# A change to a kernel

A Trainium2 kernel in raw Bass. Each change is traced through the code before it is run; then its result is given, and at the end why.

## The inputs

From the reference program:

~~~python
kernel_name = 'mk_seq_postln_d2_jaxref_r8_6c1e16'
~~~

The reference program's inputs, by name, type and shape:

~~~text
L0_attn_x: float32 [4, 512, 512]
L0_attn_A_log: float32 [512, 16]
L0_attn_D: float32 [512]
L0_attn_x_proj_w: float32 [48, 512]
L0_attn_dt_proj_w: float32 [512, 16]
L0_attn_dt_proj_b: float32 [512]
L0_ffn_router_w: float32 [512, 16]
L0_ffn_router_b: float32 [16]
L0_ffn_router_bias: float32 [16]
L0_ffn_ew1: float32 [16, 512, 128]
L0_ffn_eb1: float32 [16, 128]
L0_ffn_ew2: float32 [16, 512, 128]
L0_ffn_eb2: float32 [16, 128]
L0_ffn_ew3: float32 [16, 128, 512]
L0_ffn_eb3: float32 [16, 512]
L0_ffn_sw1: float32 [512, 256]
L0_ffn_sb1: float32 [256]
L0_ffn_sw2: float32 [512, 256]
L0_ffn_sb2: float32 [256]
L0_ffn_sw3: float32 [256, 512]
L0_ffn_sb3: float32 [512]
L1_attn_w_q: float32 [512, 512]
L1_attn_w_k: float32 [512, 512]
L1_attn_w_v: float32 [512, 512]
L1_attn_w_o: float32 [512, 512]
L1_ffn_w1: float32 [1792, 512]
L1_ffn_w1_scale: float32 [14, 4]
L1_ffn_w3: float32 [1792, 512]
L1_ffn_w3_scale: float32 [14, 4]
L1_ffn_w2: float32 [512, 1792]
L1_ffn_w2_scale: float32 [4, 14]
~~~

## The kernel

This version passes the check below. Parts that the changes do not touch are left out, as marked.

~~~python
from contextlib import ExitStack
import numpy as np
import concourse.bass as bass
from concourse import mybir
F32 = mybir.dt.float32
F32R = mybir.dt.float32r
ALU = mybir.AluOpType
ACT = mybir.ActivationFunctionType
AX = mybir.AxisListType
P = 128
BATCH, SEQ, DIM = 4, 512, 512
TOK = BATCH * SEQ
KC = DIM // P
TILES = TOK // P
NB = 512
BLOCKS = TOK // NB
PER_BLOCK = NB // P
STATE, RANK = 16, 16
EXPERTS, GROUPS, INTER = 16, 4, 128
MLPS = EXPERTS + 2
TOP = 2
# ... lines 22 to 25 left out
HEADS, DK = 32, 16
GHEADS = P // DK
UNITS = BATCH * KC
VPAD = 32
# ... lines 30 to 33 left out
FP8_MAX = 448.0
BIG = 3.0e38
class Chain:
    def __init__(self, eng, sem):
        self.eng, self.sem, self.base, self.n = eng, sem, 0, 0
    def step(self, ins):
        ins.then_inc(self.sem, 1)
        self.n += 1
    def settle(self):
        self.eng.wait_ge(self.sem, self.base + self.n)
    def enter(self, i, per):
        self.start, self.per = self.base + self.n, per
        self.base, self.n = self.start + i * per, 0
    def leave(self, times):
        assert self.n == self.per, (self.n, self.per)
        self.base, self.n = self.start + times * self.per, 0
# ... lines 50 to 67 left out
    def sem(name):
        sems.append(ctx.enter_context(nc.semaphore(f"{tag}_{name}")))
        return sems[-1]
# ... lines 71 to 74 left out
class Ahead:
    def __init__(self, nc, ctx, tag):
        sb, _, sem = scoped(nc, ctx, tag)
        self.raw = sb("raw", [P, KC * DIM])
        self.hi, self.lo = sb("hi", [P, KC * DIM], F32R), sb("lo", [P, KC * DIM], F32R)
        self.landed, self.hi_ready, self.lo_ready = sem("landed"), sem("hi_ready"), sem("lo_ready")
# ... lines 81 to 83 left out
    def split(self, pool):
        pool.wait_ge(self.landed, 16)
        pool.tensor_scalar(self.hi[:], self.raw[:], 1.0, 0.0, ALU.mult, ALU.add).then_inc(self.hi_ready, 1)
        pool.wait_ge(self.hi_ready, 1)
        pool.tensor_tensor(self.lo[:], self.raw[:], self.hi[:].bitcast(F32), ALU.subtract).then_inc(self.lo_ready, 1)
# ... lines 89 to 92 left out
def ssm_inputs(nc, a, g):
    with ExitStack() as ctx:
        sb, ps, sem = scoped(nc, ctx, "pre", reused=True)
# ... lines 96 to 104 left out
        pos = g.X[:].rearrange("p (b c) t -> p b c t", c=KC)
        rest = sb("rest", [P, KC, NB])
        rows = [ps(f"rows{k}", [P, NB]) for k in range(2)]
# ... lines 108 to 141 left out
        def _(pe):
            def project_rows(b):
# ... lines 144 to 146 left out
                for c in range(KC):
                    mm = pe.matmul(rows[b % 2][0:2 * GAP + STATE, :], wx[:, c, :], g.XT[:, c, b * NB:(b + 1) * NB],
# ... lines 149 to 163 left out
        def _(act):
            act.wait_ge(loaded, 112)
            nc.scalar.activation(g.A[:], alog[:], ACT.Exp).then_inc(a_ready, 1)
            def copy_rows(b):
# ... lines 168 to 170 left out
                nc.scalar.activation(dtin[:, b % 2, :], rows[b % 2][0:RANK, :], ACT.Copy).then_inc(rows_copied, 1)
                if b >= 2:
                    act.wait_ge(b_stored[b % 2], 16 * (b // 2))
                nc.scalar.activation(brow[:, b % 2, :], rows[b % 2][GAP:GAP + STATE, :], ACT.Copy).then_inc(rows_copied, 1)
                nc.scalar.activation(g.CT[:, b * NB:(b + 1) * NB], rows[b % 2][2 * GAP:2 * GAP + STATE, :],
                                     ACT.Copy).then_inc(rows_copied, 1)
            copy_rows(0)
            for b in range(BATCH):
# ... lines 179 to 187 left out
                nc.scalar.activation(e[:, s], e[:, s], ACT.Exp, scale=-1.0).then_inc(e_ready, 1)
# ... lines 189 to 191 left out
        def _(dve):
# ... lines 193 to 195 left out
            nc.vector.tensor_scalar(g.A[:], g.A[:], -1.0, None, ALU.mult).then_inc(a_ready, 1)
# ... lines 197 to 202 left out
            for b in range(BATCH):
# ... lines 204 to 210 left out
                nc.vector.scalar_tensor_tensor(out=ln[:, s], in0=rest[:], scalar=0.0, in1=ln[:, s], op0=ALU.is_gt,
                                               op1=ALU.mult).then_inc(masked, 1)
                dve.wait_ge(masked, b + 1)
                nc.vector.tensor_tensor(rest[:], e[:, s], rest[:], ALU.subtract).then_inc(rest_ready, 1)
# ... lines 215 to 219 left out
        def _(pool):
# ... lines 221 to 229 left out
            for b in range(BATCH):
                cols = slice(b * NB, (b + 1) * NB)
                pool.wait_ge(sum_ready, b + 1)
                pool.wait_ge(rest_ready, b + 1)
                nc.gpsimd.tensor_tensor(g.DT[:, :, cols], pos[:, b], rest[:], ALU.add).then_inc(dt_ready, 1)
                pool.wait_ge(dt_ready, b + 1)
                nc.gpsimd.tensor_tensor(g.U[:, :, cols], g.DT[:, :, cols], g.XT[:, :, cols], ALU.mult).then_inc(u_ready, 1)
def ssm_scan(nc, a, g):
    with ExitStack() as ctx:
        sb, ps, sem = scoped(nc, ctx, "scan", reused=True)
        RING = 4
        STEPS = STATE * KC
        bbc = sb("bbc", [P, RING, NB])
# ... lines 243 to 249 left out
        b_in = [sem(f"b_in{k}") for k in range(RING)]
# ... lines 251 to 258 left out
        def _(sp):
            with sp.Fori(0, BATCH) as b:
                for n in range(STATE):
                    sp.wait_ge(dbx_ready, b * STEPS + KC * (n - RING + 1) + dbx_0)
                    sp.dma_start(bbc[:, n % RING, :], g.brow_dram[n, b].partition_broadcast(P)).then_inc(b_in[n % RING], 16)
        @block.gpsimd
        def _(pool):
            pool.sem_inc(dbx_ready, dbx_0)
            with pool.Fori(0, BATCH) as b:
                for n in range(STATE):
                    pool.wait_ge(b_in[n % RING], b * (16 * STATE // RING) + 16 * (n // RING + 1))
                    wait_apart(pool, h_ready, b * STEPS + KC * (n - 1) + h_0)
                    for c in range(KC):
                        i = n * KC + c
                        nc.gpsimd.tensor_tensor(dbx[:, i % (2 * KC), :], g.U[:, c, bass.ts(b, NB)], bbc[:, n % RING, :],
                                                ALU.mult).then_inc(dbx_ready, 1)
        @block.scalar
        def _(act):
            with act.Fori(0, BATCH) as b:
                for n in range(STATE):
                    for c in range(KC):
                        i = n * KC + c
                        wait_apart(act, h_ready, b * STEPS + i - 1 + h_0)
                        nc.scalar.activation(da[:, i % 2, :], g.DT[:, c, bass.ts(b, NB)], ACT.Exp,
                                             scale=g.A[:, c, n:n + 1]).then_inc(da_ready, 1)
        @block.vector
        def _(dve):
# ... lines 286 to 288 left out
            def weigh(b, i):
# ... lines 290 to 292 left out
                nc.vector.tensor_tensor(hc[:, i % 2, :], cbc[:, (i // KC) % 2, :], h[:, i % HRING, :],
                                        ALU.mult).then_inc(hc_ready, 1)
            with dve.Fori(0, BATCH) as b:
                for i in range(STEPS):
# ... lines 297 to 299 left out
                    nc.vector.tensor_tensor_scan(h[:, i % HRING, :], da[:, i % 2, :], dbx[:, i % (2 * KC), :], 0.0,
                                                 ALU.mult, ALU.add).then_inc(h_ready, 1)
                    if i:
                        weigh(b, i - 1)
                weigh(b, STEPS - 1)
                for c in range(KC):
                    dve.wait_ge(y_used_hc, b * STEPS + STEPS - KC + c + 1 + y_used_0)
                    xs = g.XT[:, c, bass.ts(b, NB)]
                    nc.vector.scalar_tensor_tensor(out=xs, in0=xs, scalar=g.D1[:, c:c + 1], in1=y[:, c, :],
                                                   op0=ALU.mult, op1=ALU.add).then_inc(y_read, 1)
        @block.tensor
        def _(pe):
            pe.sem_inc(y_used_hc, y_used_0)
            with pe.Fori(0, BATCH) as b:
                for n in range(STATE + 1):
                    if n < STATE:
                        wait_apart(pe, hc_ready, b * STEPS + KC * (n - 1) + hc_0)
                        pe.matmul(cbc[:, n % 2, :], g.sel[:, n, :], g.CT[:, bass.ts(b, NB)], start=True,
                                  stop=True).then_inc(c_ready, 1)
                    if n == 0:
                        continue
                    for c in range(KC):
                        m = n - 1
                        i = m * KC + c
                        if m == 0:
                            pe.wait_ge(y_read, b * KC + c + 1)
                        pe.wait_ge(hc_ready, b * STEPS + i + 1 + hc_0)
                        mm = pe.matmul(y[:, c, :], g.ident[:], hc[:, i % 2, :], start=(m == 0), stop=(m == STATE - 1))
                        mm.then_inc(y_used_hc, 1)
def normalise(nc, g, tag, by_feature, out=None, quantise=False, gather=False, ahead=None):
    with ExitStack() as ctx:
        sb, ps, sem = scoped(nc, ctx, tag, reused=by_feature)
        stats = sb("stats", [P, TILES, 6])
        mv = sb("mv", [P, TILES, 2])
        std = sb("std", [P, TILES])
        rstd = sb("rstd", [P, TILES])
        eps = sb("eps", [P, 1])
        if quantise:
            amax, scale, inv = (sb(n, [P, TILES, KC]) for n in ("amax", "scale", "inv"))
            xq = sb("xq", [P, 2, DIM])
# ... lines 340 to 359 stand in the diff
            def _(pool):
                for t in range(TILES):
                    if t >= GRING:
                        pool.wait_ge(added, TOP * (t - GRING + 1))
                    for k in range(TOP):
                        nc.gpsimd.indirect_dma_start(rows[:, t % GRING, k, :], None, g.sorted_y,
                                                     bass.IndirectOffsetOnAxis(g.at[:, k, t:t + 1], 0)
                                                     ).then_inc(gathered[t % GRING], 16)
                ahead[1](pool)
        elif ahead:
            @block.gpsimd
            def _(pool):
                ahead[1](pool)
        @block.tensor
        def _(pe):
            def turn_in(t):
                if t >= RING:
                    pe.wait_ge(x_ready, t - RING + 1)
                for c in range(KC):
                    mm = pe.transpose(pr[t % RING][:, c * P:(c + 1) * P], g.XT[:, c, t * P:(t + 1) * P], g.ident[:])
                mm.then_inc(turned, 1)
            if by_feature:
                for t in range(RING - 1):
                    turn_in(t)
            for t in range(TILES + 1):
                if by_feature and 0 < t <= TILES - RING + 1:
# ... lines 386 to 392 stand in the diff
                        cols = slice(c * P, (c + 1) * P)
                        mm = pe.transpose(pt[m % 2][:, c, :], xq[:, m % 2, cols] if quantise else g.X[:, m, cols],
                                          g.ident[:])
# ... lines 396 to 465 stand in the diff
        def _(sp):
            if ahead:
                ahead[0](sp)
            if out is not None:
                rows = out.rearrange("(t p) d -> p t d", p=P)
                for t in range(0, TILES, 2):
                    sp.wait_ge(x_ready, t + 2)
                    sp.dma_start(rows[:, t:t + 2, :], g.X[:, t:t + 2, :]).then_inc(stored, 16)
                sp.wait_ge(stored, 16 * TILES // 2)
def route_and_share(nc, a, g):
    with ExitStack() as ctx:
        sb, ps, sem = scoped(nc, ctx, "route", reused=True)
        QUARTER = P // BLOCKS
        rpad = sb("rpad", [P, KC, QUARTER])
        lgT = sb("lgT", [P, NB])
        rb = sb("rb", [P, EXPERTS])
        rbias = sb("rbias", [P, EXPERTS])
        order = sb("order", [P, EXPERTS])
        b3 = sb("b3", [P, DIM])
        taken = 0
        def spare(shape):
            nonlocal taken
            n = int(np.prod(shape[1:]))
            flat = g.sums[0:shape[0], taken:taken + n]
            taken += n
            names = [f"a{k}" for k in range(len(shape) - 1)]
            return flat.rearrange(f"p ({' '.join(names)}) -> p {' '.join(names)}", **dict(zip(names, shape[1:])))
        full = [P, TILES, EXPERTS]
        grouped = [P, TILES, GROUPS]
        lg, lg2, ex, pr_, sc = (spare(full) for _ in ("lg", "lg2", "ex", "pr", "sc"))
        ms, ms2, ms3, eq, key, e1, e2, esum = (spare(full) for _ in ("ms", "ms2", "ms3", "eq", "key", "e1", "e2", "es"))
        gm, gm2, geq, gkey, g1, g2, keep, low = (spare(grouped) for _ in
                                                 ("gm", "gm2", "geq", "gkey", "g1", "g2", "keep", "low"))
        one, two, three_ = (sb(n, [P, TILES]) for n in ("one", "two", "three"))
        gT = sb("gT", [P, TOK])
        upper, ones = sb("upper", [P, P]), sb("ones", [P, P])
        steps, before, tile_no = spare([P, TILES]), spare([P, EXPERTS, EXPERTS]), spare([P, SORTED])
        held, start, end = (sb(n, [P, EXPERTS]) for n in ("held", "start", "end"))
# ... lines 504 to 508 left out
        at = spare([P, TOP, TILES])
# ... lines 510 to 515 left out
        py = [ps(f"py{k}", [P, DIM]) for k in range(PER_BLOCK)]
# ... lines 517 to 522 left out
        turned, gate_ready, dve_chain, scattered = sem("turned"), sem("gate_ready"), sem("dve_chain"), sem("scattered")
# ... lines 524 to 542 left out
        def _(pool):
# ... lines 544 to 549 left out
            for s in range(2):
                pool.wait_ge(g.shared_in[s], 16)
                nc.gpsimd.tensor_scalar(g.wh[s][:], g.raw[s][:, 0:WN], 1.0, 0.0, ALU.mult, ALU.add).then_inc(consts, 1)
                pool.wait_ge(consts, 3 + s)
                nc.gpsimd.tensor_tensor(g.wl[s][:], g.raw[s][:, 0:WN], g.wh[s][:].bitcast(F32),
                                        ALU.subtract).then_inc(g.shared_split, 1)
            nc.gpsimd.memset(gT[:], 0.0).then_inc(pads, 1)
            pool.wait_ge(placed, 1)
            for t in range(TILES):
                for k in range(TOP):
                    nc.gpsimd.indirect_dma_start(g.sorted_x, bass.IndirectOffsetOnAxis(g.at[:, k, t:t + 1], 0),
                                                 g.X[:, t, :], None).then_inc(scattered, 16)
            pool.wait_ge(scattered, 16 * TOP * TILES)
        @block.tensor
        def _(pe):
            def up(q):
                e, tb = q // BLOCKS, q % BLOCKS
                cols = slice(tb * NB, (tb + 1) * NB)
# ... lines 568 to 570 left out
                for out, at, ready in ((pg, 0, g_ready), (pu, KC * INTER, u_ready)):
                    for c in range(KC):
                        w = slice(at + c * INTER, at + (c + 1) * INTER)
                        mm = three(pe, out[q % 2][:], g.wh[e][:, w], g.wl[e][:, w], g.XH[:, c, cols],
                                   g.XL[:, c, cols], c == 0, c == KC - 1)
                    mm.then_inc(ready, 1)
            def down(q):
                e = q // BLOCKS
                pe.wait_ge(hl_ready, q + 1)
                for j in range(PER_BLOCK):
                    cols = slice(j * P, (j + 1) * P)
# ... lines 582 to 586 left out
                    three(pe, py[j][:], hh[:, q % 2, cols], hl[:, q % 2, cols], g.wh[e][:, WUP:], g.wl[e][:, WUP:],
                          e == 1, True).then_inc(y_ready, 1)
            pe.wait_ge(loaded, 144)
            for n in range(2 * KC):
                c, x = n // 2, (g.XH, g.XL)[n % 2]
# ... lines 592 to 606 left out
            for b in range(BLOCKS):
# ... lines 608 to 612 left out
                mm.then_inc(turned, 1)
# ... lines 614 to 621 left out
        def _(act):
            act.wait_ge(logits_T, 1)
            nc.scalar.activation(lgT[:], plT, ACT.Copy).then_inc(copied_T, 1)
            act.wait_ge(dve_chain, 1 + BLOCKS + 2)
            nc.scalar.activation(ex[:], lg2[:], ACT.Exp).then_inc(exped, 1)
            act.wait_ge(pads, 3)
            for b in range(BLOCKS):
                act.wait_ge(turned, b + 1)
                nc.scalar.activation(gT[0:MLPS, b * NB:(b + 1) * NB], py[b][0:MLPS, :], ACT.Copy).then_inc(gate_ready, 1)
            for q in range(STEPS):
# ... lines 632 to 639 left out
                nc.scalar.activation(hh[:, q % 2, :], h[:, q % 2, :], ACT.Copy).then_inc(hh_ready, 1)
        @block.vector
        def _(dve):
            own = Chain(dve, dve_chain)
            def along(x, n):
                return x.unsqueeze(2).to_broadcast([P, TILES, n])
            def do(ins):
                own.step(ins)
                own.settle()
            def pick(sel, v, n, eq_, key_):
                do(nc.vector.tensor_reduce(one[:], v, AX.X, ALU.max))
                do(nc.vector.tensor_tensor(eq_, v, along(one[:], n), ALU.is_equal))
                do(nc.vector.tensor_tensor(key_, eq_, order[:, 0:n].unsqueeze(1).to_broadcast([P, TILES, n]), ALU.mult))
                do(nc.vector.tensor_reduce(two[:], key_, AX.X, ALU.max))
# ... lines 654 to 659 left out
            own.step(nc.vector.memset(g.gate[:, EXPERTS:MLPS, :], 1.0))
            dve.wait_ge(logits, 1)
            for b in range(BLOCKS):
                ins = nc.vector.tensor_tensor(lg[:, b * PER_BLOCK:(b + 1) * PER_BLOCK, :], pl[:, :, b, 0:EXPERTS],
                                              rb[:].unsqueeze(1).to_broadcast([P, PER_BLOCK, EXPERTS]), ALU.add)
                if b < BLOCKS - 1:
                    own.step(ins)
            do(ins)
            do(nc.vector.tensor_reduce(three_[:], lg[:], AX.X, ALU.max))
            do(nc.vector.tensor_tensor(lg2[:], lg[:], along(three_[:], EXPERTS), ALU.subtract))
            dve.wait_ge(exped, 1)
            do(nc.vector.tensor_reduce(one[:], ex[:], AX.X, ALU.add))
            do(nc.vector.reciprocal(two[:], one[:]))
            do(nc.vector.tensor_tensor(pr_[:], ex[:], along(two[:], EXPERTS), ALU.mult))
            do(nc.vector.tensor_tensor(sc[:], pr_[:], rbias[:].unsqueeze(1).to_broadcast(full), ALU.add))
            do(nc.vector.tensor_reduce(gm[:].rearrange("p t g -> p (t g)"), by_group(sc), AX.X, ALU.max))
            pick(g1[:], gm[:], GROUPS, geq[:], gkey[:])
            do(nc.vector.scalar_tensor_tensor(out=gm2[:], in0=g1[:], scalar=-BIG, in1=gm[:], op0=ALU.mult, op1=ALU.add))
            pick(g2[:], gm2[:], GROUPS, geq[:], gkey[:])
            do(nc.vector.tensor_tensor(keep[:], g1[:], g2[:], ALU.add))
            do(nc.vector.tensor_scalar(low[:], keep[:], -1.0, BIG, ALU.add, ALU.mult))
            do(nc.vector.tensor_tensor(by_group(ms), by_group(sc), per_group(keep), ALU.mult))
            do(nc.vector.tensor_tensor(by_group(ms2), by_group(ms), per_group(low), ALU.add))
            pick(e1[:], ms2[:], EXPERTS, eq[:], key[:])
            do(nc.vector.scalar_tensor_tensor(out=ms3[:], in0=e1[:], scalar=-BIG / 2, in1=ms2[:], op0=ALU.mult,
# ... lines 685 to 689 left out
            nc.vector.tensor_tensor(g.gate[:, 0:EXPERTS, :].rearrange("p e t -> p t e"), esum[:], sc[:],
                                    ALU.mult).then_inc(gated, 1)
            for k, e in enumerate((e1, e2)):
                do(nc.vector.tensor_tensor(chosen[:], e[:], sc[:], ALU.mult))
                do(nc.vector.tensor_reduce(g.weight[:, k, :], chosen[:], AX.X, ALU.add))
            dve.wait_ge(ranked, 1)
            do(nc.vector.tensor_tensor_scan(until[:].rearrange("p e t -> p (e t)"), inner[:].rearrange("p e t -> p (e t)"),
                                            total.rearrange("p e t -> p (e t)"), 0.0, ALU.mult, ALU.add))
            do(nc.vector.tensor_tensor(at_row[:], until[:], total, ALU.subtract))
# ... lines 699 to 701 left out
            do(nc.vector.tensor_reduce(held[:], over[:], AX.X, ALU.add))
            do(nc.vector.tensor_tensor(early[:], before[:], held[:].unsqueeze(1).to_broadcast([P, EXPERTS, EXPERTS]),
                                       ALU.mult))
            do(nc.vector.tensor_reduce(start[:], early[:], AX.X, ALU.add))
            do(nc.vector.tensor_tensor(end[:], start[:], held[:], ALU.add))
            do(nc.vector.tensor_scalar(start[:], start[:], float(P), None, ALU.mult))
            do(nc.vector.tensor_tensor(place[:], at_row[:].rearrange("p e t -> p t e"), start[:].unsqueeze(1).to_broadcast(full), ALU.add))
            for k, e in enumerate((e1, e2)):
                do(nc.vector.tensor_tensor(chosen[:], e[:], place[:], ALU.mult))
                do(nc.vector.tensor_reduce(at[:, k, :], chosen[:], AX.X, ALU.add))
            own.settle()
# ... lines 713 to 715 left out
            do(nc.vector.tensor_reduce(owner[:], past[:], AX.X, ALU.add))
            do(nc.vector.tensor_scalar(g.owner[:], owner[:], EXPERTS - 1.0, None, ALU.min))
            def hidden(q):
# ... lines 719 to 722 left out
                nc.vector.scalar_tensor_tensor(out=h[:, q % 2, :], in0=pu[q % 2][:], scalar=g.raw[q // BLOCKS][:, WN + 1:WN + 2],
                                               in1=silu[:, q % 2, :], op0=ALU.add, op1=ALU.mult).then_inc(h_ready, 1)
                dve.wait_ge(hh_ready, q + 1)
                nc.vector.tensor_tensor(hl[:, q % 2, :], h[:, q % 2, :], hh[:, q % 2, :].bitcast(F32),
                                        ALU.subtract).then_inc(hl_ready, 1)
            def add(q):
                for j in range(PER_BLOCK):
# ... lines 730 to 733 left out
                    base = g.X if q < BLOCKS else g.Y
                    nc.vector.tensor_tensor(g.Y[:, t, :], py[j][:], base[:, t, :], ALU.add).then_inc(y_added, 1)
# ... lines 736 to 740 left out
def sorted_experts(nc, a, g):
    with ExitStack() as ctx:
        sb, ps, sem = scoped(nc, ctx, "exp", reused=True)
# ... lines 744 to 750 left out
        pt = [ps(f"pt{k}", [P, KC, P]) for k in range(2)]
        pgu = [[ps(f"p{n}{k}", [P, NB]) for n in "gu"] for k in range(2)]
        py = [ps(f"py{k}", [P, DIM]) for k in range(2)]
# ... lines 754 to 757 left out
        x_turned, xl_ready, u_ready, h_ready = sem("x_turned"), sem("xl_ready"), sem("u_ready"), sem("h_ready")
        up_lo, down_lo, y_ready, y_copied = sem("up_lo"), sem("down_lo"), sem("y_ready"), sem("y_copied")
        AHEAD = TURN
        block = ctx.enter_context(nc.Block())
        def steps(eng, stages):
            for n in range(TURN):
                for lag, do in stages:
                    if n >= lag:
                        do(n - lag, n - lag)
            with eng.Fori(1, SORTED // TURN) as i:
                for n in range(TURN):
                    for lag, do in stages:
                        do(i * TURN + (n - lag), (n - lag) % TURN)
            for n in range(max(lag for lag, _ in stages)):
# ... lines 772 to 775 left out
        def _(sp):
            def load_x(j, s):
                sp.wait_ge(x_turned, j - TURN + 1 + AHEAD)
# ... lines 779 to 788 left out
            def store_y(j, s):
                sp.wait_ge(y_copied, j + 1 + AHEAD)
# ... lines 791 to 798 left out
        def _(pool):
# ... lines 800 to 805 left out
            def down_weights_lo(j, s):
                pool.wait_ge(down_hi, j + 1)
                wait_apart(pool, y_ready, j - 1 + AHEAD)
                nc.gpsimd.tensor_tensor(g.wl[s % 2][:, WUP:WN], raw[s][:, WUP:WN], g.wh[s % 2][:, WUP:WN].bitcast(F32),
                                        ALU.subtract).then_inc(down_lo, 1)
            steps(pool, [(0, up_weights_hi), (1, down_weights_lo)])
        @block.tensor
        def _(pe):
            pe.sem_inc(x_turned, AHEAD)
            pe.sem_inc(u_ready, AHEAD)
            pe.sem_inc(y_ready, AHEAD)
            def turn(j, s):
# ... lines 818 to 821 left out
                mm.then_inc(x_turned, 1)
# ... lines 823 to 833 left out
            def down(j, s):
# ... lines 835 to 837 left out
                pe.wait_ge(y_copied, j - 1 + AHEAD)
# ... lines 839 to 842 left out
        def _(act):
            act.sem_inc(y_copied, AHEAD)
            def y_copy(j, s):
                act.wait_ge(y_ready, j + 1 + AHEAD)
                wait_apart(act, y_stored[s % 2], (j - s % 2) * 8 + 16)
                nc.scalar.activation(y[s % 2][:], py[s % 2][:], ACT.Copy).then_inc(y_copied, 1)
            def x_hi(j, s):
                act.wait_ge(x_turned, j + 1 + AHEAD)
                act.wait_ge(u_ready, j - 1 + AHEAD)
                nc.scalar.activation(xh[s % 2][:], pt[s % 2][:], ACT.Copy).then_inc(xh_ready, 1)
            def down_weights_hi(j, s):
                act.wait_ge(w_in[s], (j - s) * (16 // TURN) + 16)
                act.wait_ge(y_ready, j - 1 + AHEAD)
                nc.scalar.activation(g.wh[s % 2][:, WUP:WN], raw[s][:, WUP:WN], ACT.Copy).then_inc(down_hi, 1)
# ... lines 857 to 861 left out
            def h_hi(j, s):
                act.wait_ge(h_ready, j + 1 + AHEAD)
                act.wait_ge(y_ready, j - 1 + AHEAD)
                nc.scalar.activation(hh[s % 2][:], h[s % 2][:], ACT.Copy).then_inc(hh_ready, 1)
            steps(act, [(3, y_copy), (0, x_hi), (1, down_weights_hi), (1, gate), (1, h_hi)])
        @block.vector
        def _(dve):
# ... lines 869 to 871 left out
            def x_lo(j, s):
                dve.wait_ge(xh_ready, j + 1)
                nc.vector.tensor_tensor(xl[s % 2][:], pt[s % 2][:], xh[s % 2][:].bitcast(F32),
                                        ALU.subtract).then_inc(xl_ready, 1)
            def up_weights_lo(j, s):
                dve.wait_ge(up_hi, j + 1)
                nc.vector.tensor_tensor(g.wl[s % 2][:, 0:WUP], raw[s][:, 0:WUP], g.wh[s % 2][:, 0:WUP].bitcast(F32),
                                        ALU.subtract).then_inc(up_lo, 1)
            def hidden(j, s):
                dve.wait_ge(u_ready, j + 1 + AHEAD)
                dve.wait_ge(s_ready, j + 1)
                nc.vector.scalar_tensor_tensor(out=h[s % 2][:], in0=pgu[s % 2][1][:, 0:P], scalar=raw[s][:, WN + 1:WN + 2],
                                               in1=silu[s % 2][:], op0=ALU.add, op1=ALU.mult).then_inc(h_ready, 1)
            def h_lo(j, s):
                dve.wait_ge(hh_ready, j + 1)
                nc.vector.tensor_tensor(hl[s % 2][:], h[s % 2][:], hh[s % 2][:].bitcast(F32),
                                        ALU.subtract).then_inc(hl_ready, 1)
            steps(dve, [(0, x_lo), (0, up_weights_lo), (1, hidden), (1, h_lo)])
def project(nc, a, g):
    with ExitStack() as ctx:
        sb, ps, sem = scoped(nc, ctx, "proj")
# ... lines 893 to 901 left out
        hi_ready, lo_ready, v_ready = sem("hi_ready"), sem("lo_ready"), sem("v_ready")
# ... lines 903 to 906 left out
        def _(sp):
# ... lines 908 to 910 left out
            for q in range(QK):
                which, unit = q // (KC * BLOCKS), (q % BLOCKS) * KC + (q // BLOCKS) % KC
                sp.wait_ge(hi_ready, q + 1)
# ... lines 914 to 923 left out
        def _(pool):
# ... lines 925 to 927 left out
            for k in (1, 2):
                pool.wait_ge(w_in[k], 16)
                nc.gpsimd.tensor_scalar(wh[k][:], raw[k], 1.0, 0.0, ALU.mult, ALU.add).then_inc(w_hi, 1)
                pool.wait_ge(w_hi, k)
                nc.gpsimd.tensor_tensor(wl[k][:], raw[k], wh[k][:].bitcast(F32), ALU.subtract).then_inc(w_split, 1)
        @block.tensor
        def _(pe):
# ... lines 935 to 950 left out
            for t in range(TILES):
                bank_free(QK + t)
                for c in range(KC):
                    w = slice(c * DIM, (c + 1) * DIM)
                    cols = slice(t * P, (t + 1) * P)
# ... lines 956 to 959 left out
        def _(act):
            for q in range(QK):
# ... lines 962 to 964 left out
                nc.scalar.activation(hi[:, q % 2, :], po[q % 4][:], ACT.Copy).then_inc(hi_ready, 1)
            act.wait_ge(pads, 2)
            for t in range(TILES):
# ... lines 968 to 970 left out
                nc.scalar.activation(v[:, t % 2, :, 0:DK], po[t % 4][:].rearrange("p (h d) -> p h d", d=DK),
                                     ACT.Copy).then_inc(v_ready, 1)
        @block.vector
        def _(dve):
            for q in range(QK):
                dve.wait_ge(hi_ready, q + 1)
                nc.vector.tensor_tensor(lo[:, q % 2, :], po[q % 4][:], hi[:, q % 2, :].bitcast(F32),
                                        ALU.subtract).then_inc(lo_ready, 1)
def attend(nc, a, g):
    with ExitStack() as ctx:
        sb, ps, sem = scoped(nc, ctx, "att")
        SET = 4
        SETS = HEADS // SET
        RING = 4
# ... lines 985 to 987 left out
        MROW = 96
# ... lines 989 to 1001 left out
        loaded = [sem(f"loaded{k}") for k in range(RING)]
        v_in = [sem(f"v_in{k}") for k in range(RING)]
        m_in = [sem(f"m_in{k}") for k in range(RING)]
        q_pads, k_pads, first_ready, second_ready, max_turned = sem("q_pads"), sem("k_pads"), sem("first_ready"), sem("second_ready"), sem("max_turned")
        mh_ready, ml_ready, dve_chain = sem("mh_ready"), sem("ml_ready"), sem("dve_chain")
        exp_done, exp_0 = sem("exp_done"), 2
        pv_done, pv_0 = sem("pv_done"), RING * STEPS
# ... lines 1009 to 1014 left out
        def load(sp, b, w):
            slot = w % RING
            sp.wait_ge(pv_done, PER_B * b + STEPS * (w - RING) + STEPS + pv_0)
# ... lines 1018 to 1023 left out
            cols = slice(SET * VPAD * (w % SETS), SET * VPAD * (w % SETS + 1))
            sp.dma_start(v[slot][:], g.v_dram[bass.ds((b + w // SETS) * STEPS, STEPS), :, cols].rearrange("t p c -> p t c")
                         ).then_inc(v_in[slot], 16)
        def load_max(sp, b, w):
            sp.wait_ge(ml_ready, SETS * b + w + 1)
            for r, src in ((0, mh), (1, ml)):
                rows = slice(MROW + r * SET, MROW + (r + 1) * SET)
                sp.dma_start(qs[w % RING][rows, :, :].bitcast(F32),
                             src[w % 2][:].bitcast(F32).unsqueeze(1).to_broadcast([SET, SET, NB])
                             ).then_inc(m_in[w % RING], 16)
# ... lines 1034 to 1050 left out
        def _(pool):
            for k in range(RING):
                nc.gpsimd.memset(ks[k][64:P, :, :].bitcast(F32), 0.0).then_inc(k_pads, 1)
                pool.wait_ge(k_pads, 3 * k + 1)
                rows = ks[k][MROW:MROW + 2 * SET, :, :]
# ... lines 1056 to 1061 left out
        def _(pe):
# ... lines 1063 to 1065 left out
            def first(b, step, item):
                w, n = step // STEPS, (step % STEPS) * 4 + item
                head, qt = n // 4, n % 4
                if n == 0:
# ... lines 1070 to 1072 left out
                    pe.wait_ge(loaded[w % RING], 128 * (SETS // RING) * b + 128 * (w // RING + 1))
                m = 4 * step + item
                pe.wait_ge(max_done, 4 * PER_B * b + m - 1 + max_0)
                pe.matmul(p_first[m % 2][:], qs[w % RING][0:MROW, head, qt * P:(qt + 1) * P],
                          ks[w % RING][0:MROW, head, :], start=True, stop=True).then_inc(first_ready, 1)
# ... lines 1078 to 1084 left out
            def second(b, step, pair):
                s, kt = step // STEPS, step % STEPS
                if kt == 0 and pair == 0:
                    pe.wait_ge(m_in[s % RING], 32 * (SETS // RING) * b + 32 * (s // RING + 1))
# ... lines 1089 to 1093 left out
            def weigh(b, step):
                s, kt = step // STEPS, step % STEPS
                if kt == 0:
                    pe.wait_ge(v_in[s % RING], 16 * (SETS // RING) * b + 16 * (s // RING + 1))
# ... lines 1098 to 1144 left out
        def _(act):
            act.sem_inc(exp_done, exp_0)
            act.sem_inc(o_copied, copied_0)
            def exps(b, step, pair):
# ... lines 1149 to 1151 left out
                nc.scalar.activation(prob[step % 2][:, js, :], p_second[:, js, :], ACT.Exp,
                                     scale=DK ** -0.5).then_inc(exp_done, 1)
            def high_max(b, w):
                act.wait_ge(turned_m, SETS * b + w + 1 + turned_0)
                nc.scalar.activation(mh[w % 2][:], p_turn[0:SET, :], ACT.Copy, scale=-1.0).then_inc(mh_ready, 1)
            def copy_out(b, s):
                act.wait_ge(pv_done, PER_B * b + STEPS * (s + 1) + pv_0)
                act.wait_ge(o_turned, SETS * b + s - 1 + o_turned_0)
                nc.scalar.activation(o_sb[s % 2][:], p_out[:], ACT.Copy).then_inc(o_copied, 1)
# ... lines 1161 to 1176 left out
        def _(dve):
# ... lines 1178 to 1188 left out
            def low_max(b, w):
                dve.wait_ge(mh_ready, SETS * b + w + 1)
                nc.vector.scalar_tensor_tensor(out=ml[w % 2][:], in0=p_turn[0:SET, :], scalar=-1.0,
                                               in1=mh[w % 2][:].bitcast(F32), op0=ALU.mult,
                                               op1=ALU.subtract).then_inc(ml_ready, 1)
            def divide(b, s):
                dve.wait_ge(o_turned, SETS * b + s + 1 + o_turned_0)
                o = p_turn[:].rearrange("p (t h d) -> p t h d", t=STEPS, h=SET)
                nc.vector.reciprocal(rec[:].unsqueeze(3), o[:, :, :, DK:DK + 1]).then_inc(dve_chain, 1)
                dve.wait_ge(dve_chain, SETS * b + s + 1)
# ... lines 1199 to 1201 left out
                nc.vector.tensor_tensor(dst, o[:, :, :, 0:DK], rec[:].unsqueeze(3).to_broadcast([P, STEPS, SET, DK]),
                                        ALU.mult).then_inc(o_done, 1)
# ... lines 1204 to 1226 left out
def attention_out(nc, a, g):
    with ExitStack() as ctx:
        sb, ps, sem = scoped(nc, ctx, "wo")
# ... lines 1230 to 1232 left out
        pt = [ps(f"pt{k}", [P, KC, P]) for k in range(2)]
        po = [ps(f"po{k}", [P, DIM]) for k in range(2)]
        turned, hi_ready, lo_ready, product, added = (sem("turned"), sem("hi_ready"), sem("lo_ready"), sem("product"),
                                                      sem("added"))
        block = ctx.enter_context(nc.Block())
        @block.tensor
        def _(pe):
            for t in range(TILES + 1):
                if t < TILES:
# ... lines 1242 to 1245 left out
                    mm.then_inc(turned, 1)
                if t:
                    m = t - 1
                    if m >= 2:
                        pe.wait_ge(added, m - 1)
# ... lines 1251 to 1257 left out
        def _(act):
            for t in range(TILES):
                act.wait_ge(turned, t + 1)
                if t >= 2:
                    act.wait_ge(product, t - 1)
                nc.scalar.activation(th[:, t % 2], pt[t % 2][:], ACT.Copy).then_inc(hi_ready, 1)
        @block.vector
        def _(dve):
            for t in range(TILES + 1):
                if t < TILES:
                    dve.wait_ge(hi_ready, t + 1)
                    nc.vector.tensor_tensor(tl[:, t % 2], pt[t % 2][:], th[:, t % 2].bitcast(F32),
                                            ALU.subtract).then_inc(lo_ready, 1)
                if t:
                    m = t - 1
                    dve.wait_ge(product, m + 1)
                    nc.vector.tensor_tensor(g.Y[:, m, :], po[m % 2][:], g.X[:, m, :], ALU.add).then_inc(added, 1)
class PairWeights:
# ... lines 1276 to 1279 left out
        sb, _, sem = scoped(nc, ctx, "pairs")
# ... lines 1281 to 1295 left out
    def scale(self, pool, p):
# ... lines 1297 to 1299 left out
        pool.tensor_tensor(blocks, blocks, sc, ALU.mult).then_inc(self.chain, 1)
        pool.wait_ge(self.chain, 2 * p + 1)
    def split(self, pool, p, s):
        pool.tensor_scalar(self.wh[s][:], self.raw[:], 1.0, 0.0, ALU.mult, ALU.add).then_inc(self.chain, 1)
        pool.wait_ge(self.chain, 2 * p + 2)
        pool.tensor_tensor(self.wl[s][:], self.raw[:], self.wh[s][:].bitcast(F32), ALU.subtract).then_inc(self.split_ready, 1)
def quantised_mlp(nc, a, g):
    with ExitStack() as ctx:
        sb, ps, sem = scoped(nc, ctx, "ffn")
# ... lines 1309 to 1313 left out
        amax = sb("amax", [P, 2])
        scale = sb("scale", [P, 2])
        inv = sb("inv", [P, 2])
# ... lines 1317 to 1319 left out
        pt = [ps(f"pt{k}", [P, 2, P]) for k in range(2)]
        py = [ps(f"py{k}", [P, DIM]) for k in range(2)]
        dve_chain = sem("dve_chain")
        g_ready, s_ready, hh_ready = sem("g_ready"), sem("s_ready"), sem("hh_ready")
        u_used, used_0 = sem("u_used"), 2
        turned, turned_0 = sem("turned"), 2
# ... lines 1326 to 1353 left out
        def _(pe):
            pe.sem_inc(y_ready, y_0)
            pe.sem_inc(turned, turned_0)
            def pair(p, s):
                def up(t):
                    pe.wait_ge(u_used, TILES * p + t - 1 + used_0)
                    for c in range(KC):
                        w = slice(c * 2 * PAIR, (c + 1) * 2 * PAIR)
                        cols = slice(t * P, (t + 1) * P)
# ... lines 1363 to 1403 left out
        def _(dve):
            own = Chain(dve, dve_chain)
# ... lines 1406 to 1410 left out
            def pair(p, s):
                def hidden(t):
# ... lines 1413 to 1419 left out
                    own.step(nc.vector.tensor_reduce(amax[:], h[:].rearrange("p (i k) -> p i k", k=P), AX.X, ALU.max,
                                                     apply_absolute_value=True))
# ... lines 1422 to 1457 left out
        sb, _, sem = scoped(nc, ctx, "all")
        g.ident = sb("ident", [P, P])
        g.gate = sb("gate", [P, MLPS, TILES])
        g.weight, g.at = sb("weight", [P, TOP, TILES]), sb("at", [P, TOP, TILES], mybir.dt.int32)
# ... lines 1462 to 1465 left out
        g.Y = sums[:].rearrange("p (t d) -> p t d", t=TILES)
        g.X = sb("X", [P, TILES, DIM])
# ... lines 1468 to 1479 left out
            g.XH = sb("XH", [P, KC, TOK], F32R)
# ... lines 1481 to 1500 left out
            g.XH = sb("XH", [P, KC, TOK], F32R)
# ... lines 1502 to 1565 left out
~~~

## The check

Each version is built for the chip and then run in the instruction-level simulator with its race detector on. The run must end, and the outputs must be finite and agree with the reference within bounds. A version can fail by a data race, a semaphore race, a deadlock, NaN or inf, wrong values, a read of memory that it has not written, or a refusal by the build. The simulator fills memory that was never written with NaN and refuses most reads of bytes that still belong to an earlier tile.

## Change 1, to the kernel above

~~~diff
--- before.py
+++ after.py
@@ -340,20 +340,25 @@
         RING = 4
         pr = [ps(f"pr{k}", [P, DIM]) for k in range(RING)] if by_feature else None
         pt = [ps(f"pt{k}", [P, KC, P]) for k in range(2)] if out is None else None
-        x_ready, dve_chain = sem("x_ready"), sem("dve_chain")
+        x_ready = sem("x_ready")
         if by_feature:
             turned = sem("turned")
         if gather:
             GRING = 4
             rows = sb("rows", [P, GRING, TOP, DIM])
-            gathered, added = [sem(f"gathered{k}") for k in range(GRING)], sem("added")
+            gathered = [sem(f"gathered{k}") for k in range(GRING)]
         if out is None:
             x_turned, hi_ready, lo_ready = sem("x_turned"), sem("hi_ready"), sem("lo_ready")
         else:
             stored = sem("stored")
         var_ready, std_ready, eps_ready = sem("var_ready"), sem("std_ready"), sem("eps_ready")
         if quantise:
-            xq_ready, y_copied = sem("xq_ready"), sem("y_copied")
+            xq_ready, y_copied, inv_ready = sem("xq_ready"), sem("y_copied"), sem("inv_ready")
+            amax_ready, scale_ready = sem("amax_ready"), sem("scale_ready")
+        if gather:
+            added = sem("added")
+        stats_ready, rstd_ready = sem("stats_ready"), sem("rstd_ready")
+        LAG = 3 if quantise else 2
         block = ctx.enter_context(nc.Block())
         if gather:
             @block.gpsimd
@@ -386,7 +391,7 @@
                     turn_in(t + RING - 2)
                 if t and out is None:
                     m = t - 1
-                    pe.wait_ge(xq_ready if quantise else x_ready, m + 1)
+                    pe.wait_ge(xq_ready if quantise else x_ready, KC * (m + 1) if quantise else m + 1)
                     if m >= 2:
                         pe.wait_ge(lo_ready, m - 1)
                     for c in range(KC):
@@ -396,70 +401,82 @@
                     mm.then_inc(x_turned, 1)
         @block.vector
         def _(dve):
-            own = Chain(dve, dve_chain)
             nc.vector.memset(eps[:], EPS).then_inc(eps_ready, 1)
+            def source(t):
+                return pr[t % RING][:] if by_feature else g.Y[:, t, :]
             def low_part(m):
                 dve.wait_ge(hi_ready, m + 1)
                 cols = slice(m * P, (m + 1) * P)
                 nc.vector.tensor_tensor(g.XL[:, :, cols], pt[m % 2][:], g.XH[:, :, cols].bitcast(F32),
                                         ALU.subtract).then_inc(lo_ready, 1)
+            def largest(m):
+                dve.wait_ge(x_ready, m + 1)
+                nc.vector.tensor_reduce(amax[:, m, :], g.X[:, m, :].rearrange("p (c k) -> p c k", k=P), AX.X,
+                                        ALU.max, apply_absolute_value=True).then_inc(amax_ready, 1)
+            def block_scale(m):
+                dve.wait_ge(amax_ready, m + 1)
+                nc.vector.tensor_scalar(scale[:, m, :], amax[:, m, :], 1.0 / FP8_MAX, 1e-12, ALU.mult,
+                                        ALU.add).then_inc(scale_ready, 1)
+            def inverse(m):
+                dve.wait_ge(scale_ready, m + 1)
+                nc.vector.reciprocal(inv[:, m, :], scale[:, m, :]).then_inc(inv_ready, 1)
             def quantised(m):
-                dve.wait_ge(x_ready, m + 1)
-                own.step(nc.vector.tensor_reduce(amax[:, m, :], g.X[:, m, :].rearrange("p (c k) -> p c k", k=P), AX.X,
-                                                 ALU.max, apply_absolute_value=True))
-                own.settle()
-                own.step(nc.vector.tensor_scalar(scale[:, m, :], amax[:, m, :], 1.0 / FP8_MAX, 1e-12, ALU.mult, ALU.add))
-                own.settle()
-                own.step(nc.vector.reciprocal(inv[:, m, :], scale[:, m, :]))
-                own.settle()
+                dve.wait_ge(inv_ready, m + 1)
                 if m >= 2:
                     dve.wait_ge(x_turned, m - 1)
                 for c in range(KC):
                     cols = slice(c * P, (c + 1) * P)
-                    ins = nc.vector.tensor_scalar(xq[:, m % 2, cols], g.X[:, m, cols], inv[:, m, c:c + 1],
-                                                  scale[:, m, c:c + 1], ALU.mult, ALU.mult)
-                    if c < KC - 1:
-                        own.step(ins)
-                ins.then_inc(xq_ready, 1)
-            def source(t):
-                return pr[t % RING][:] if by_feature else g.Y[:, t, :]
-            for t in range(TILES + 2):
-                if t < TILES:
-                    if by_feature:
-                        dve.wait_ge(turned, t + 1)
-                    if gather:
-                        dve.wait_ge(gathered[t % GRING], 16 * TOP * (t // GRING + 1))
-                        for k in range(TOP):
-                            nc.vector.scalar_tensor_tensor(out=g.Y[:, t, :], in0=rows[:, t % GRING, k, :],
-                                                           scalar=g.weight[:, k, t:t + 1], in1=g.Y[:, t, :],
-                                                           op0=ALU.mult, op1=ALU.add).then_inc(added, 1)
-                            dve.wait_ge(added, TOP * t + k + 1)
-                    own.step(nc.vector.bn_stats(stats[:, t, :], source(t)))
-                    own.settle()
-                    nc.vector.bn_aggr(mv[:, t, :], stats[:, t, :]).then_inc(var_ready, 1)
-                if 1 <= t <= TILES:
-                    m = t - 1
-                    dve.wait_ge(std_ready, m + 1)
-                    own.step(nc.vector.reciprocal(rstd[:, m:m + 1], std[:, m:m + 1]))
-                    own.settle()
-                    nc.vector.tensor_scalar(g.X[:, m, :], source(m), mv[:, m, 0:1], rstd[:, m:m + 1], ALU.subtract,
-                                            ALU.mult).then_inc(x_ready, 1)
-                    if quantise:
-                        quantised(m)
-                if t >= 2 and out is None:
-                    low_part(t - 2)
+                    nc.vector.tensor_scalar(xq[:, m % 2, cols], g.X[:, m, cols], inv[:, m, c:c + 1],
+                                            scale[:, m, c:c + 1], ALU.mult, ALU.mult).then_inc(xq_ready, 1)
+            def add_row(t, k):
+                if k == 0:
+                    dve.wait_ge(gathered[t % GRING], 16 * TOP * (t // GRING + 1))
+                else:
+                    dve.wait_ge(added, TOP * t + k)
+                nc.vector.scalar_tensor_tensor(out=g.Y[:, t, :], in0=rows[:, t % GRING, k, :],
+                                               scalar=g.weight[:, k, t:t + 1], in1=g.Y[:, t, :],
+                                               op0=ALU.mult, op1=ALU.add).then_inc(added, 1)
+            def stats_of(t):
+                if by_feature:
+                    dve.wait_ge(turned, t + 1)
+                if gather:
+                    dve.wait_ge(added, TOP * (t + 1))
+                nc.vector.bn_stats(stats[:, t, :], source(t)).then_inc(stats_ready, 1)
+            def variance(t):
+                dve.wait_ge(stats_ready, t + 1)
+                nc.vector.bn_aggr(mv[:, t, :], stats[:, t, :]).then_inc(var_ready, 1)
+            def inverse_std(m):
+                dve.wait_ge(std_ready, m + 1)
+                nc.vector.reciprocal(rstd[:, m:m + 1], std[:, m:m + 1]).then_inc(rstd_ready, 1)
+            def centre(m):
+                dve.wait_ge(rstd_ready, m + 1)
+                nc.vector.tensor_scalar(g.X[:, m, :], source(m), mv[:, m, 0:1], rstd[:, m:m + 1], ALU.subtract,
+                                        ALU.mult).then_inc(x_ready, 1)
+            stages = [(0, stats_of), (1, inverse_std), (0, variance), (1, centre)]
+            if gather:
+                stages = [(0, lambda t: add_row(t, 0)), (1, inverse_std), (1, centre), (0, lambda t: add_row(t, 1)),
+                          (LAG, low_part), (0, stats_of), (0, variance)]
+            elif quantise:
+                stages = [(0, stats_of), (2, block_scale), (1, inverse_std), (0, variance), (2, inverse), (1, centre),
+                          (2, quantised), (1, largest), (LAG, low_part)]
+            elif out is None:
+                stages.insert(1, (LAG, low_part))
+            for t in range(TILES + LAG):
+                for lag, stage in stages:
+                    if 0 <= t - lag < TILES:
+                        stage(t - lag)
         @block.scalar
         def _(act):
             act.wait_ge(eps_ready, 1)
-            for t in range(TILES + 2):
+            for t in range(TILES + LAG):
                 if t < TILES:
                     act.wait_ge(var_ready, t + 1)
                     nc.scalar.activation(std[:, t:t + 1], mv[:, t, 1:2], ACT.Sqrt, bias=eps[:, 0:1]).then_inc(std_ready, 1)
                 if quantise and 1 <= t <= TILES:
                     act.wait_ge(x_ready, t)
                     nc.scalar.activation(g.Y[:, t - 1, :], g.X[:, t - 1, :], ACT.Copy).then_inc(y_copied, 1)
-                if t >= 2 and out is None:
-                    m = t - 2
+                if t >= LAG and out is None:
+                    m = t - LAG
                     act.wait_ge(x_turned, m + 1)
                     nc.scalar.activation(g.XH[:, :, m * P:(m + 1) * P], pt[m % 2][:], ACT.Copy).then_inc(hi_ready, 1)
         @block.sync
~~~

### Trace

1. The hunks in order.
- Hunk 1, semaphores of `normalise`: `dve_chain` goes. `inv_ready`, `amax_ready`, `scale_ready` (quantise only), `stats_ready` and `rstd_ready` come in, and `added` moves. `LAG = 3 if quantise else 2`.
- Hunk 2, PE: the wait on `xq_ready` becomes `KC * (m + 1)`.
- Hunk 3, DVE: the chain becomes stage functions over `amax`, `scale`, `inv`, `xq`, `stats`, `mv`, `rstd`, `g.X`, `g.Y`, `pt`, `pr`. The stage lists differ for gather, quantise and plain, and run over `range(TILES + LAG)`.
- Hunk 3, ACT: the loop runs to `TILES + LAG`, and the `g.XH` copy handles `m = t - LAG`.

2. Does every removed `own` wait have a replacement?
- `bn_stats` increments `stats_ready`, and `variance` waits `t + 1`.
- `rstd` is written with `rstd_ready`, and `centre` waits `m + 1`.
- `mv` in `centre` has no direct wait on DVE. However, `inverse_std(m)` waited `std_ready >= m + 1`, and ACT gave that after its own wait on `var_ready >= m + 1`, so `bn_aggr` of tile m had completed.
- `amax` to `scale` to `inv` is guarded by `amax_ready`, `scale_ready` and `inv_ready`, each at `m + 1`.
- `scale` in `quantised` is covered because `inverse(m)` waited `scale_ready` earlier in the same queue.
The Trainium skill's Vector page warns that DRAIN alone does not make a same-engine read-after-write safe. Each such pair here has a semaphore, so no data race comes from this.

3. Hunk 2. `quantised(m)` increments `xq_ready` once for each of 4 columns. After m = 0 it is 4, after m = 5 it is 24, after m = 15 it is 64. PE waits 4, 24 and 64. The counts agree, and `if m >= 2: dve.wait_ge(x_turned, m - 1)` guards the slot `m % 2`: for m = 2 it needs `x_turned >= 1`, which is tile 0.

4. Quantise order on DVE, trip t = 3: `stats_of(3)`, `block_scale(1)`, `inverse_std(2)`, `variance(3)`, `inverse(1)`, `centre(2)`, `quantised(1)`, `largest(2)`, `low_part(0)`.
- `low_part(0)` waits `hi_ready >= 1`. ACT gives it in trip 3, after `var_ready >= 4` (`variance(3)`, already issued by DVE), after `x_ready >= 3` (`centre(2)`, already issued) and after `x_turned >= 1` (PE tile 0, fed by `quantised(0)` in trip 2).
- In the last trip, t = 18, only `low_part(15)` and ACT's copy of tile 15 remain.
- ACT overwrites `g.Y[:, t - 1, :]` only after `x_ready >= t`, so `centre` has read it.
This branch has no cycle, because `low_part` stands last.

5. Plain branch, `elif out is None: stages.insert(1, (LAG, low_part))`, with LAG = 2. The list becomes `[(0, stats_of), (2, low_part), (1, inverse_std), (0, variance), (1, centre)]`. Here `low_part` stands before `variance`. Can its wait be met?
- DVE trip 0: `stats_of(0)`, `variance(0)` gives `var_ready` 1.
- DVE trip 1: `stats_of(1)`, `inverse_std(0)` (needs `std_ready >= 1`, given by ACT trip 0), `variance(1)` gives `var_ready` 2, `centre(0)` gives `x_ready` 1.
- DVE trip 2: `stats_of(2)`, then `low_part(0)`, which stops at `dve.wait_ge(hi_ready, m + 1)` with value 1.
- ACT trip 0: std(0). `t >= LAG` is false.
- ACT trip 1: std(1). False again.
- ACT trip 2: `act.wait_ge(var_ready, t + 1)` wants 3. Only below that, at `if t >= LAG and out is None`, comes the copy for m = 0 that increments `hi_ready`.
`var_ready` is 2. The third increment is `variance(2)`, which stands behind `low_part(0)` in the same DVE queue. DVE waits for `hi_ready` 1 from ACT, and ACT waits for `var_ready` 3 from DVE.

6. Could something else break the cycle? `hi_ready` in this function is incremented only by ACT's `g.XH` copy, and `var_ready` only by `bn_aggr`. Neither gets a starting offset in the printed lines; the only ACT line before the loop is `act.wait_ge(eps_ready, 1)`. ACT's stream is one in-order program, so the wait of trip 2 cannot be passed to reach the copy. In the old code `low_part(t - 2)` was the last action of DVE's trip, after `bn_aggr` of t, so ACT could reach its copy.

7. Is the plain branch taken? The call with `by_feature` follows the scan and turns `g.XT` into `g.X`. `route_and_share` then reads `g.XH` and `g.XL` in `up`. The only printed writers of those two are ACT's copy and `low_part` in `normalise`, in the plain case both under `out is None`. The call lines themselves are left out, but a by-feature call with `out` set would leave the router without its operands. PE's `turn_in` does not help: it prefills tiles 0, 1 and 2, so `turned` reaches 3 and `stats_of(2)` runs. The stall is the one in step 5.

8. Gather branch: `add_row(t, 0)`, `inverse_std(t-1)`, `centre(t-1)`, `add_row(t, 1)`, `low_part(t-2)`, `stats_of(t)`, `variance(t)`. At t = 2, `low_part(0)` again waits `hi_ready >= 1` ahead of `variance(2)`, while ACT trip 2 waits `var_ready >= 3`. The same cycle appears there, should the run ever reach it. Its additions are otherwise ordered: `add_row(t, 1)` waits `added >= 2t + 1`, `stats_of` waits `2(t + 1)`, and Pool's ring wait `TOP * (t - GRING + 1)` still matches two increments per tile.

9. The output branch has neither `low_part` nor `pt`. Its list is `stats_of(t)`, `inverse_std(t-1)`, `variance(t)`, `centre(t-1)`. `inverse_std(t-1)` needs std(t-1), which ACT issues after `variance(t-1)` of the previous trip. At t = 16 only the lag-1 stages run, and t = 17 is empty. It closes.

10. Weighing. Orderings of data, slot reuse and counts hold. The fault met first is in the by-feature normalisation: at trip 2 DVE is parked on `hi_ready >= 1` and ACT on `var_ready >= 3`. It depends on no timing and occurs on every schedule. The gather call repeats it later. The forecast is a deadlock.

Verdict before the run: it deadlocks (chance of passing: 3 in 100).

### Result

The version deadlocked.

~~~text
DeadlockException: Deadlock detected!
simulate(): machine quiescent with 45 timeline(s) still parked — deadlock:
  core 0 I-2182: parked on SemWait { wait: SyncWait { sync_type: semaphore, id: 137, ant_name: Some("ln1_x_ready"), wait_mode: sem_ge_imm, wait_value: Some(2), wait_reg: None }, receive_overhead_ns: 29 }
  core 0 I-2343: parked on SemWait { wait: SyncWait { sync_type: semaphore, id: 140, ant_name: Some("ln1_hi_ready"), wait_mode: sem_ge_imm, wait_value: Some(1), wait_reg: None }, receive_overhead_ns: 7 }
[cut]
~~~

## Trying a fix

Steps 5 and 8 found it. `ln1_hi_ready` at 1 is `low_part(0)`; `ln1_x_ready` at 2 is PE's wait for m = 1, fed by `centre(1)` behind it. ACT's `var_ready` 3 falls in the cut. Both stage lists need `low_part` after `variance`.

~~~diff
--- before.py
+++ after.py
@@ -456,10 +456,10 @@
             if gather:
                 stages = [(0, lambda t: add_row(t, 0)), (1, inverse_std), (1, centre), (0, lambda t: add_row(t, 1)),
-                          (LAG, low_part), (0, stats_of), (0, variance)]
+                          (0, stats_of), (0, variance), (LAG, low_part)]
             elif quantise:
                 stages = [(0, stats_of), (2, block_scale), (1, inverse_std), (0, variance), (2, inverse), (1, centre),
                           (2, quantised), (1, largest), (LAG, low_part)]
             elif out is None:
-                stages.insert(1, (LAG, low_part))
+                stages.append((LAG, low_part))
             for t in range(TILES + LAG):
                 for lag, stage in stages:
~~~

In trip 2 `variance(2)` now raises `var_ready` to 3 before `low_part(0)` waits, so ACT reaches its copy. That copy needs only `x_turned` 1, fed by `centre(0)` of trip 1. PE's `lo_ready` waits name older tiles, and the last trip, t = 17, drains tile 15. No count or allocation changes. What remains is a fault later in the run that the first deadlock hid; a pass is likely. Chance of passing: 91 in 100.

The patched version passed the check.

The run confirms that the deadlock is gone with both lists changed; the patched version was not run on a chip. The patch cures the fault and gives up the early place of `low_part` in the plain and gather lists, a part of the change. No run tested the gather edit alone. "Both stage lists need" claims too much: what is needed is that the cycle be opened. The printed lines show no further fault.

## Why change 1 failed

The rule comes from the code: a stage may not wait for an increment that the other engine issues only after a wait on a later stage of this queue.

By the code a chip would hang too: each engine runs its own stream and a semaphore wait holds it, as the Trainium skill's big-picture page describes (not run).

The trace in hindsight. The forecast of a deadlock was right. Step 5 decided it, and step 6 excluded other sources of the increments. Steps 3 and 4 also hold on a recount: `xq_ready` at 4, 24 and 64, and the quantise trips to t = 18.

Step 7 rested on left-out call lines. The failing run bears it out: in the gather list `centre(1)` stands ahead of `low_part(0)` in trip 2, so a wait for `x_ready` 2 would have been met there. Only the plain list leaves it parked.

Step 8 named the same cycle for the gather list. The failing run stopped before it could show that one, and the patched version has `low_part` after `variance` there as well.

To carry over. When stages of a software pipeline are reordered on one engine, walk the first trip in which the lagged stage runs against the partner engine's statement order, and check that the partner's awaited increment does not stand behind a wait on a stage that now comes later in this queue.
